# A change to a kernel

A Trainium2 kernel in Tile for eight cores. Each change is traced through the code before it is run; then its result is given, and at the end why.

## The inputs

From the reference program:

~~~python
kernel_name = 'mk_xattn_ffn_d1_seqx_r4_f7578e'
~~~

The reference program's inputs, by name, type and shape, before any split over the cores:

~~~text
x: bfloat16 [4, 512, 512]
ctx_2048: bfloat16 [4, 512, 512]
L0_ffn_Wg: bfloat16 [512, 4]
L0_ffn_bg: bfloat16 [4]
L0_ffn_W1: bfloat16 [4, 512, 2048]
L0_ffn_W2: bfloat16 [4, 2048, 512]
~~~

## The kernel

This version passes the check below. Parts that the changes do not touch are left out, as marked.

~~~python
import concourse.bass as bass
import concourse.tile as tile
from concourse import mybir
from concourse.libnrt import PhysicalAddress, get_dma_mask_from_physical, logical_to_physical_core_id
F32 = mybir.dt.float32
BF = mybir.dt.bfloat16
ALU = mybir.AluOpType
ACT = mybir.ActivationFunctionType
AX = mybir.AxisListType
GROUPS = [list(range(8))]
def input_shard_spec():
    rows = (("core_a", "core_b"), "hbm", None)
    return {
        "x": rows,
        "ctx_2048": rows,
        "L0_ffn_W1": (("core_a", "core_b"), None, None),
        "L0_ffn_W2": (("core_a", "core_b"), None, None),
    }
N_ENG = 8
def root_of(arm):
    first = arm.logical - arm.logical % 8
    phys = logical_to_physical_core_id(first, arm.node_id_4)
    pa = PhysicalAddress.from_phys(phys)
    mask, left = 0, get_dma_mask_from_physical(arm.pa.phys, phys)
    for e in reversed(range(16)):
        if (left >> e) & 1 and mask.bit_count() < N_ENG:
            mask |= 1 << e
    return pa, mask
def kernel(tc, ins, outs):
# ... lines 30 to 33 left out
    V, S, G, T = nc.vector, nc.scalar, nc.gpsimd, nc.tensor
    pid = V.partition_id()
    pid_all = nc.partition_id()
    with tc.sbuf_pool(name="const", bufs=1) as cp, \
# ... lines 38 to 40 left out
        ET = mybir.EngineType
        with tc.manual_schedule(engines={ET.PE, ET.Activation, ET.DVE, ET.Pool}):
            xt = [cp.tile([128, 512], BF, name=f"xt{t}") for t in range(2)]
            xw = [cp.tile([128, 4, 132], BF, name=f"xw{t}") for t in range(2)]
            ct = [cp.tile([128, 512], BF, name=f"ct{t}") for t in range(2)]
# ... lines 46 to 48 left out
            wgb = cp.tile([128, 4, 4], BF, name="wgb")
            nc.sync.dma_start(out=wgb[:], in_=wg.rearrange("(k p) e -> p k e", p=128))
            bgb = cp.tile([128, 4], BF, name="bgb")
            nc.sync.dma_start(out=bgb[:], in_=bg[None, :].broadcast_to([128, 4]))
            w1s = cp.tile([128, 4, 2048], BF, name="w1s")
            w2s = cp.tile([128, 16, 512], BF, name="w2s")
# ... lines 55 to 61 left out
            zero = cp.tile([128, 512], BF, name="zero")
            V.memset(zero[:], 0.0)
            eps = cp.tile([128, 1], F32, name="eps")
            V.memset(eps[:], 1e-5)
            mhalf = cp.tile([128, 1], F32, name="mhalf")
            V.memset(mhalf[:], -0.5)
            tiny = cp.tile([128, 1], F32, name="tiny")
            V.memset(tiny[:], 1e-30)
            bd64 = cp.tile([128, 128], BF, name="bd64")
# ... lines 71 to 73 left out
            lb = cp.tile([128, 1], F32, name="lb")
            V.memset(lb[:], 0.34657359027997264 * 30)
            l5 = cp.tile([128, 1], F32, name="l5")
            V.memset(l5[:], 0.34657359027997264 * 30 + 1.6094379124341003)
            c64 = cp.tile([128, 128], BF, name="c64")
# ... lines 79 to 81 left out
            oneb = cp.tile([128, 128], BF, name="oneb")
            V.memset(oneb[:], 1.0)
            diff = cp.tile([128, 128], F32, name="diff")
            G.iota(diff[:], pattern=[[1, 128]], base=0, channel_multiplier=-1, allow_small_or_imprecise_dtypes=True)
            idb = cp.tile([128, 128], BF, name="idb")
            G.tensor_scalar(out=idb[:], in0=diff[:], scalar1=0.0, scalar2=None, op0=ALU.is_equal)
            vT = cp.tile([128, 4, 4, 65], BF, name="vT")
            G.memset(vT[:, :, :, 64:65], 1.0)
            tri = cp.tile([128, 128], BF, name="tri")
            G.tensor_scalar(out=tri[:], in0=diff[:], scalar1=0.5, scalar2=None, op0=ALU.is_gt)
            idw = cp.tile([128, 4, 132], F32, name="idw")
            G.tensor_scalar(out=idw[:, :, 0:128], in0=diff[:].unsqueeze(1).broadcast_to([128, 4, 128]), scalar1=0.0,
                            scalar2=None, op0=ALU.is_equal)
            iota = cp.tile([128, 512], BF, name="iota")
            G.iota(iota[:], pattern=[[1, 512]], base=-256, channel_multiplier=0, allow_small_or_imprecise_dtypes=True)
            iotap = cp.tile([128, 4], F32, name="iotap")
            G.iota(iotap[:], pattern=[[128, 4]], base=-256, channel_multiplier=1, allow_small_or_imprecise_dtypes=True)
            h3 = cp.tile([128, 2, 4, 4], BF, name="h3")
            ntri = cp.tile([128, 4, 4], F32, name="ntri")
            sel4 = cp.tile([32, 2, 4], F32, name="sel4")
            selb = cp.tile([32, 2, 4], F32, name="selb")
            iotan = cp.tile([128, 128], BF, name="iotan")
            ntri_b = cp.tile([128, 128], BF, name="ntri_b")
            halfb = cp.tile([128, 1], BF, name="halfb")
            iotas = cp.tile([128, 128], F32, name="iotas")
            noneb = cp.tile([128, 128], BF, name="noneb")
            cid64 = cp.tile([128, 1], F32, name="cid64")
            dm2 = cp.tile([128, 64], F32, name="dm2")
            dmn = cp.tile([128, 64], F32, name="dmn")
            def pool_consts():
                G.memset(h3[:], 0.0)
                for i in range(2):
                    G.memset(hb2[:, i:i + 1], 128.0 - 256.0 * i)
                G.memset(row0[:], 0.0)
                G.memset(row0[0:1, :], 1.0)
                for i, v in enumerate((65536.0, 512.0, 8.0)):
                    G.memset(k3[:, i, :], v)
                for t in range(2):
                    G.memset(zs[t][:, 0, :], 0.0)
                G.memset(ntri[:], 0.0)
                for i in range(1, 4):
                    G.memset(ntri[:, i, 0:i], -1e-30)
                G.iota(sel4[:], pattern=[[-16, 2], [-4, 4]], base=0, channel_multiplier=1, allow_small_or_imprecise_dtypes=True)
                G.tensor_scalar(out=selb[:], in0=sel4[:], scalar1=-0.5, scalar2=None, op0=ALU.is_gt)
                G.tensor_scalar(out=sel4[:], in0=sel4[:], scalar1=3.5, scalar2=None, op0=ALU.is_lt)
                G.tensor_tensor(out=selb[:], in0=selb[:], in1=sel4[:], op=ALU.mult)
                for g in range(2):
                    G.iota(cid64[64 * g:64 * g + 64, :], pattern=[[0, 1]], base=0, channel_multiplier=1, allow_small_or_imprecise_dtypes=True)
                G.tensor_tensor(out=dmn[:], in0=idb[:, 0:64], in1=idb[:, 64:128], op=ALU.add)
                G.tensor_scalar(out=dm2[:], in0=dmn[:], scalar1=2.0, scalar2=None, op0=ALU.mult)
                G.tensor_scalar(out=dmn[:], in0=dmn[:], scalar1=-1.0, scalar2=None, op0=ALU.mult)
                G.tensor_scalar(out=ntri_b[:], in0=tri[:], scalar1=-1.0, scalar2=None, op0=ALU.mult)
                G.memset(noneb[:], -1.0)
                G.memset(halfb[:], 0.5)
                G.tensor_scalar(out=iotas[:], in0=iota[:, 256:384], scalar1=1.0 / 128, scalar2=-(2.0 ** -21), op0=ALU.mult, op1=ALU.add)
                G.tensor_scalar(out=iotan[:], in0=iota[:, 256:384], scalar1=1.0 / 128, scalar2=None, op0=ALU.mult)
            def tile_of(shape, dt, name):
                return cp.tile(shape, dt, name=name)
# ... lines 140 to 166 left out
            hbase = tile_of([128, 1], F32, "hbase")
            hb2 = tile_of([128, 2], F32, "hb2")
            row0 = tile_of([128, 128], BF, "row0")
# ... lines 170 to 181 left out
            srow = tile_of([128, 4, 256], BF, "srow")
            comb = tile_of([128, 8, 256], BF, "comb")
            def warm(tile, n, on):
                m = on.shape[-1]
                for _ in range(n):
                    T.matmul(tile[0:m, 0, :], lhsT=on, rhs=zero[0:on.shape[0], :], start=True, stop=True)
            def pse(shape, name, dt=F32):
                return ps.tile(shape, dt, name=name, tag="sm")
            def big(shape, name):
                return pb.tile(shape, F32, name=name, tag="big")
            def bn(t):
                V.bn_stats(out=st1[t][:], in_=xt[t][:])
                V.bn_aggr(out=mv1[t][:], in_=st1[t][:])
            def rstd(t):
                if t == 0:
                    S.activation(out=rs1[t][:], in_=mv1[t][:, 1:2], func=ACT.Ln, bias=eps[:])
                    S.activation(out=rs1[t][:], in_=rs1[t][:], func=ACT.Exp, scale=-0.5)
                    return
                G.tensor_scalar(out=rs1[t][:], in0=mv1[t][:, 1:2], scalar1=1e-5, scalar2=None, op0=ALU.add)
                G.tensor_tensor(out=rs1[t][:], in0=rs1[t][:], in1=mhalf[:], op=ALU.pow)
            ALL, H0, H1 = slice(0, 512), slice(0, 256), slice(256, 512)
            def sums(sq, ss, c=ALL):
                T.matmul(ss[:, c], lhsT=bd64[:], rhs=sq[:, c], start=True, stop=True)
            def ln_of(i, ss, c=ALL):
                S.activation(out=lns[i][:, c], in_=ss[:, c], func=ACT.Ln, scale=float(2.0 ** 30), bias=tiny[:])
            def exp_of(i, dst, bias, c=ALL):
                S.activation(out=dst[:, c], in_=lns[i][:, c], func=ACT.Exp, scale=-0.5, bias=bias[:])
            def center(E, t, c=ALL):
                E.tensor_scalar(out=q0[t][:, c], in0=xt[t][:, c], scalar1=mv1[t][:, 0:1], scalar2=rs1[t][:], op0=ALU.subtract, op1=ALU.mult)
            def qsq(t, c):
                V.tensor_tensor(out=sqq[t][:, c], in0=q0[t][:, c], in1=q0[t][:, c], op=ALU.mult)
            def pool_fin(dst, r, src, floor):
                G.tensor_scalar(out=r, in0=r, scalar1=floor, scalar2=None, op0=ALU.min)
                G.tensor_tensor(out=dst, in0=r, in1=src, op=ALU.mult)
            def kfin(E, t):
                if E is G:
                    return pool_fin(kn[t][:], rk[t][:], ct[t][:], 1e12)
                E.scalar_tensor_tensor(out=kn[t][:], in0=rk[t][:], scalar=1e12, in1=ct[t][:], op0=ALU.min, op1=ALU.mult)
            def qfin(E, t, c=ALL):
                if E is G:
                    return pool_fin(qn[t][:, c], rq[t][:, c], q0[t][:, c], 5e12)
                E.scalar_tensor_tensor(out=qn[t][:, c], in0=rq[t][:, c], scalar=5e12, in1=q0[t][:, c], op0=ALU.min, op1=ALU.mult)
            def trans(src, name):
                tp = pse([128, 4, 128], name, BF)
                for k in range(4):
                    T.transpose(tp[:, k, :], src[:, 128 * k:128 * k + 128], idb[:])
                return tp
            def trans_x():
                tp = pb.tile([128, 4, 256], BF, name="tpx", tag="big")
                for t in range(2):
                    for k in range(4):
                        T.transpose(tp[:, k, 128 * t:128 * t + 128], xt[t][:, 128 * k:128 * k + 128], idb[:])
                return tp
            def v_evac(t, tp):
                V.tensor_copy(out=vT[:, :, 2 * t:2 * t + 2, 0:64], in_=tp[:].rearrange("p k (h d) -> p k h d", h=2))
            def scores(u, i, n=0):
                t, qj = u // 2, 2 * (u % 2) + i
                sp = big([128, 2, 512], "sp")
                warm(sp, n, zero[:, 0:128])
                for h in range(2):
                    hs = slice(64 * h, 64 * h + 64)
                    T.matmul(sp[:, h, :], lhsT=qn[t][hs, 128 * qj:128 * qj + 128], rhs=kn[t][hs, :], start=True, stop=True)
                return sp
            def smax(u, i, sp):
                t, qj = u // 2, 2 * (u % 2) + i
                V.tensor_reduce(out=negm[:, t, qj, :], in_=sp[:], axis=AX.X, op=ALU.max, negate=True)
            def maxrow(u, E):
# ... lines 249 to 255 left out
                mt = wp.tile([128, 256], BF, name="mt")
# ... lines 257 to 261 left out
            def wtile(n=0):
                sp = big([128, 2, 2, 256], "st")
                wfill(sp, n)
                return sp
            def wfill(sp, n):
                warm(sp[:].rearrange("p h k q -> p h (k q)"), n, zero[:, 0:128])
            def weights(u, kp, mt, sp=None):
                t, qh = u // 2, u % 2
                sp = sp or wtile()
                for k in range(2):
                    kk = 128 * (2 * kp + k)
                    for h in range(2):
                        hs = slice(64 * h, 64 * h + 64)
                        T.matmul(sp[:, h, k, :], lhsT=kn[t][hs, kk:kk + 128], rhs=qn[t][hs, 256 * qh:256 * qh + 256],
                                 start=True, stop=False)
                    for h in range(2):
                        hs = slice(64 * h, 64 * h + 64)
                        T.matmul(sp[:, h, k, :], lhsT=c64[hs, :], rhs=mt[hs, :], start=False, stop=True)
                return sp
            def expo(sp):
                sm = wp.tile([128, 2, 2, 256], BF, name="smT", bufs=4)
                S.activation(out=sm[:], in_=sp[:], func=ACT.Exp)
                return sm
            def values(u, half, sm, ov):
                t = u // 2
                for n in range(8):
                    h, j, k = n // 4, n // 2 % 2, n % 2
                    T.matmul(ov[:, j, h, :], lhsT=sm[:, h, k, 128 * j:128 * j + 128],
                             rhs=vT[:, 2 * half + k, 2 * t + h, :], start=(half == 0 and n == 0), stop=(half == 1 and n == 7))
            def atts(u, ov):
                rd = wp.tile([128, 2, 2, 1], F32, name="rd")
                V.reciprocal(out=rd[:], in_=ov[:, :, :, 64:65])
                V.tensor_tensor(out=att[u][:].rearrange("p j (h d) -> p j h d", h=2), in0=ov[:, :, :, 0:64],
                                in1=rd[:].broadcast_to([128, 2, 2, 64]), op=ALU.mult)
            def rows(u, xp=None):
                t, qh = u // 2, u % 2
                xp = pse([128, 2, 132], "xp")[:] if xp is None else xp
                T.matmul(xp, lhsT=idb[:], rhs=xw[t][:, 2 * qh:2 * qh + 2, :], start=True, stop=False)
                for j in range(2):
                    T.matmul(xp[:, j, :], lhsT=att[u][:, j, :], rhs=idw[:, 2 * qh + j, :], start=False, stop=(j == 1))
                return xp
            def bn2(u, xp):
                V.bn_stats(out=st2[:, u // 2, u % 2, :], in_=xp[:, :, 0:128])
            def lsum(u, xp):
                V.tensor_reduce(out=lgp[:, u, :], in_=xp[:, :, 128:132].rearrange("p j e -> p e j"), axis=AX.X, op=ALU.add)
            def lpre(t):
                V.tensor_tensor(out=lga[:, t, :], in0=lgp[:, 2 * t, :], in1=lpx[:, t, :], op=ALU.add)
            def lpost(t):
                V.tensor_tensor(out=lga[:, t, :], in0=lgp[:, 2 * t + 1, :], in1=lga[:, t, :], op=ALU.add)
            def x1c(u, xp):
                t, qh = u // 2, u % 2
                S.copy(out=x1[:, t, 256 * qh:256 * qh + 256].rearrange("p (j c) -> p j c", j=2), in_=xp[:, :, 0:128])
            def rstd2(t):
                V.bn_aggr(out=mv2[:, t, :], in_=st2[:, t, :, :])
                S.activation(out=rs2[:, t:t + 1], in_=mv2[:, t, 1:2], func=ACT.Ln, bias=eps[:])
                S.activation(out=rs2[:, t:t + 1], in_=rs2[:, t:t + 1], func=ACT.Exp, scale=-0.5)
            def logits_x(lq):
                for t in range(2):
                    for j in range(4):
                        T.matmul(lq[:, t, 0:12], lhsT=xT[:, j, 128 * t:128 * t + 128],
                                 rhs=wg3[:, j].rearrange("p k e -> p (k e)"), start=(j == 0), stop=(j == 3))
                V.tensor_reduce(out=lpx[:], in_=lq[:, :, 0:12].rearrange("p t (k e) -> p t e k", k=3), axis=AX.X, op=ALU.add)
            def gate(t):
                lgt = lg[:, t, :]
                nmx = wp.tile([128, 1], F32, name="nmx")
                em = wp.tile([128, 4], F32, name="em")
                c1 = wp.tile([128, 4, 4], F32, name="c1")
                rk_ = wp.tile([128, 4], F32, name="rk_")
                sm = wp.tile([128, 1], F32, name="sm")
                t3 = wp.tile([128, 3, 4], F32, name="t3")
                z = zs[t]
                d4 = wp.tile([128, 4, 4], F32, name="d4")
                def pre():
                    lgt_ = lga[:, t, :]
                    V.tensor_tensor(out=d4[:], in0=lgt_.unsqueeze(1).broadcast_to([128, 4, 4]),
                                    in1=lgt_.unsqueeze(2).broadcast_to([128, 4, 4]), op=ALU.subtract)
# ... lines 338 to 344 left out
                def expg():
                    S.activation(out=em[:], in_=lgt, func=ACT.Exp, bias=nmx[:])
# ... lines 347 to 355 left out
            def mix(a, b):
                for i in range(max(len(a), len(b))):
                    for o in (a, b):
                        if i < len(o):
                            o[i]()
            def cmask(t, e):
                if t == 0:
                    return S.activation(out=cm[:, t, e, :], in_=iotas[:], func=ACT.Sign, scale=-1.0, bias=zs[t][:, 3, e:e + 1])
                V.tensor_scalar(out=cm[:, t, e, :], in0=iotan[:], scalar1=zs[t][:, 3, e:e + 1], scalar2=None, op0=ALU.is_le)
            def normed(t):
                G.tensor_scalar(out=xn[:, t, :], in0=x1[:, t, :], scalar1=mv2[:, t, 0:1], scalar2=rs2[:, t:t + 1],
                                op0=ALU.subtract, op1=ALU.mult)
# ... lines 368 to 475 left out
            atts(1, ov1)
            V.tensor_copy(out=sel[:], in_=selb[:, :, bass.ds(pid // 2, 1)].rearrange("p t o -> p (t o)"))
            V.tensor_copy(out=hbase[:], in_=hb2[:, bass.ds(pid % 2, 1)])
            w30 = weights(3, 0, mt3)
            e30 = expo(w30)
# ... lines 481 to 549 left out
            hp = pse([32, 128], "hp", BF)
            T.transpose(hp[:], h3[:].rearrange("p t e k -> p (t e k)"), idb[:])
            V.tensor_copy(out=pay[:], in_=hp[:])
            for e in range(4):
# ... lines 554 to 566 left out
        rall = cp.tile([32, 8, 128], BF, name="rall")
        xall = cp.tile([128, 8, 2, 512], BF, name="xall")
        slall = cp.tile([128, 8, 32], BF, name="slall")
        call = cp.tile([128, 8, 4], BF, name="call")
        stk = cp.tile([128, 16], F32, name="stk")
        xe = cp.tile([128, 32], BF, name="xe")
        xc = cp.tile([128, 33], BF, name="xc")
        V.memset(xc[:, 0:1], 0.0)
        offi = cp.tile([128, 12], mybir.dt.int32, name="offi")
        mine = cp.tile([128, 16], F32, name="mine")
        base = cp.tile([128, 16], F32, name="base")
        V.tensor_scalar(out=base[:], in0=hbase[:].broadcast_to([128, 16]), scalar1=-1.0, scalar2=256.0, op0=ALU.mult, op1=ALU.add)
        V.tensor_scalar(out=base[:, 0:1], in0=hbase[:], scalar1=-1.0, scalar2=128.0, op0=ALU.mult, op1=ALU.add)
        slb = cp.tile([128, 32], BF, name="slb")
        ordered = {ET.PE, ET.Activation, ET.DVE}
        with tc.collective(replica_groups=GROUPS, shared_outs=[rall[:], xall[:], slall[:], call[:]], sems=4) as cc:
# ... lines 583 to 585 left out
            cc.wait_inc(cc.sems[0], n1, acquire=[rall[:]])
            cc.wait_inc(cc.sems[3], n4, acquire=[call[:]])
            cc.wait_inc(cc.sems[1], n2, acquire=[xall[:]])
            with tc.manual_schedule(engines=ordered):
                rep = [pb.tile([128, 2, 512], F32, name=f"rep{t}", tag="big")[:, 0, :] for t in range(2)]
                for t in range(2):
                    for g in range(2):
                        T.matmul(rep[t][64 * g:64 * g + 64, :], lhsT=sel[:, t:t + 1].broadcast_to([32, 64]),
                                 rhs=rall[:, 4 * g:4 * g + 4, :].rearrange("p r f -> p (r f)"), start=True, stop=True)
                bits = (7, 13, 19)
                lo = None
                for r in range(3):
                    step = 2.0 ** -bits[r]
                    cd = wp.tile([128, 1], F32, name="cd")
                    if r == 0:
                        ind = wp.tile([128, 1], BF, name="ind")
                        V.tensor_reduce(out=cd[:], in_=call[:, :, bass.ds(pid // 2, 1)].rearrange("p r o -> p o r"), axis=AX.X, op=ALU.add)
                        V.tensor_scalar(out=ind[:], in0=cd[:], scalar1=-0.5, scalar2=None, op0=ALU.is_ge)
                        lom = lom0
                    else:
                        jd = wp.tile([128, 512], BF, name="jd")
                        V.tensor_scalar(out=jd[:], in0=rep[0], scalar1=cand[:], scalar2=None,
                                        op0=ALU.is_ge, op1=ALU.add, accum_out=cd[:])
                        ca = wp.tile([128, 1], F32, name="ca")
                        ja = wp.tile([128, 512], BF, name="ja")
                        S.activation(out=ja[:], in_=rep[1], func=ACT.Sign, scale=-1.0, bias=cand[:], accum_out=ca[:])
                        lom = wp.tile([128, 1], F32, name="lom")
                        V.tensor_scalar(out=lom[:], in0=lo[:], scalar1=-step, scalar2=None, op0=ALU.add)
                    if r == 2:
                        V.tensor_scalar(out=stk[:], in0=stk[:], scalar1=lom[:], scalar2=1.0 / step, op0=ALU.subtract, op1=ALU.mult)
                    if r < 2:
                        pre = wp.tile([128, 1], F32, name="pre")
                        V.scalar_tensor_tensor(out=pre[:], in0=cid64[:], scalar=2.0 ** -bits[r + 1], in1=lom[:],
                                               op0=ALU.mult, op1=ALU.add)
                    if r == 0:
                        cnt = ps.tile([128, 1], F32, name="cnt", tag="sm")
                        T.matmul(cnt[:], lhsT=oneb[:], rhs=ind[:], start=True, stop=True)
                        tk = ps.tile([128, 16], F32, name="tk", tag="sm")
                        for i in range(8):
                            T.matmul(tk[:, 2 * i:2 * i + 2], lhsT=rall[:, i, :], rhs=sel[:], start=True, stop=True)
                        warm(jk2, 4, ind[:].broadcast_to([128, 128]))
                    else:
                        cm_ = ps.tile([128, 64], F32, name="cm_", tag="sm")
                        T.matmul(cm_[:], lhsT=ca[:].broadcast_to([128, 128]), rhs=dmn[:], start=True, stop=False)
                        T.matmul(cm_[:], lhsT=cd[:].broadcast_to([128, 128]), rhs=dm2[:], start=False, stop=True)
                        warm(jk2, 4 if r == 1 else 2, jd[:, 0:128])
                        cnt = wp.tile([128, 1], F32, name="cntd")
                        jc = wp.tile([128, 64], BF, name="jc")
                        V.tensor_scalar(out=jc[:], in0=cm_[:], scalar1=-0.5, scalar2=None, op0=ALU.is_ge, op1=ALU.add, accum_out=cnt[:])
                    if r < 2:
                        cand = wp.tile([128, 1], F32, name="cand")
                        V.scalar_tensor_tensor(out=cand[:], in0=cnt[:], scalar=step, in1=pre[:], op0=ALU.mult, op1=ALU.add)
                        lo = wp.tile([128, 1], F32, name="lo")
                        V.scalar_tensor_tensor(out=lo[:], in0=cnt[:], scalar=step, in1=lom[:], op0=ALU.mult, op1=ALU.add)
                    if r == 1:
                        S.copy(out=stk[:], in_=tk[:])
                glu = wp.tile([128, 1], F32, name="glu")
                S.activation(out=glu[:], in_=cnt[:], func=ACT.Gelu)
                V.tensor_scalar(out=xe[:, 0:16], in0=stk[:], scalar1=-1.0, scalar2=cnt[:], op0=ALU.add, op1=ALU.is_ge)
                V.tensor_scalar(out=xe[:, 16:32], in0=stk[:], scalar1=cnt[:], scalar2=None, op0=ALU.is_ge)
                V.tensor_tensor_scan(out=xc[:, 1:33], data0=oneb[:, 0:32], data1=xe[:], initial=0.0, op0=ALU.mult, op1=ALU.add)
                dp = [None, None] + [pb.tile([128, 2, 512], F32, name=f"dp{d}", tag="big") for d in (2, 3)]
                dv = [None, None] + [p[:, 0, :] for p in dp[2:]]
                for d in (2, 3):
                    T.matmul(dv[d], lhsT=zero[:, 0:128], rhs=zero[:], start=True, stop=False)
                pc = ps.tile([128, 32], F32, name="pc", tag="sm")
                T.matmul(pc[:], lhsT=oneb[:], rhs=xc[:, 0:32], start=True, stop=False)
                T.matmul(pc[:, 0:16], lhsT=noneb[:], rhs=xc[:, 16:17].broadcast_to([128, 16]), start=False, stop=False)
                T.matmul(pc[:, 16:32], lhsT=noneb[:], rhs=xc[:, 0:16], start=False, stop=True)
                pp = ps.tile([128, 32], F32, name="pp", tag="sm")
                T.matmul(pp[:], lhsT=tri[:], rhs=xe[:], start=True, stop=False)
                T.matmul(pp[:], lhsT=oneb[:], rhs=xc[:, 0:32], start=False, stop=False)
                T.matmul(pp[:, 16:32], lhsT=ntri_b[:], rhs=xe[:, 0:16], start=False, stop=False)
                T.matmul(pp[:, 0:16], lhsT=noneb[:], rhs=xc[:, 16:17].broadcast_to([128, 16]), start=False, stop=False)
                T.matmul(pp[:, 16:32], lhsT=noneb[:], rhs=xc[:, 0:16], start=False, stop=True)
                warm(jk2, 3, xe[:])
                isin = wp.tile([128, 16], F32, name="isin")
                slot = wp.tile([128, 16], F32, name="slot")
                local = wp.tile([128, 16], F32, name="local")
                off = wp.tile([128, 12], F32, name="off")
                V.tensor_scalar(out=base[:, 2:14], in0=pc[:, 18:30], scalar1=512.0, scalar2=None, op0=ALU.min)
                V.tensor_scalar(out=slot[:], in0=pp[:, 16:32], scalar1=512.0, scalar2=None, op0=ALU.min)
                V.tensor_tensor(out=base[:, 2:14], in0=base[:, 2:14], in1=pc[:, 2:14], op=ALU.add)
                V.tensor_tensor(out=slot[:], in0=slot[:], in1=pp[:, 0:16], op=ALU.add)
                V.tensor_scalar(out=off[:], in0=base[:, 2:14], scalar1=hbase[:], scalar2=0.0, op0=ALU.add, op1=ALU.max)
                V.scalar_tensor_tensor(out=isin[:], in0=pp[:, 16:32], scalar=512.0, in1=xe[:, 16:32], op0=ALU.is_lt, op1=ALU.mult)
                V.tensor_tensor(out=local[:], in0=slot[:], in1=base[:], op=ALU.subtract)
                V.tensor_scalar(out=offi[:], in0=off[:], scalar1=384.0, scalar2=None, op0=ALU.min)
                V.tensor_tensor(out=isin[:], in0=isin[:], in1=xe[:, 0:16], op=ALU.max)
                V.scalar_tensor_tensor(out=mine[:], in0=local[:], scalar=-128.0, in1=isin[:], op0=ALU.add, op1=ALU.mult)
                dp[0:2] = [ps.tile([128, 512], F32, name=f"dp{d}", tag="sm") for d in range(2)]
                dv[0:2] = [p[:] for p in dp[0:2]]
                for d in range(2):
                    T.matmul(dv[d], lhsT=zero[:, 0:128], rhs=zero[:], start=True, stop=False)
                _, offs = nc.values_load_multi_w_load_instructions(
                    offi[0:1, :], engines=[ET.PE], min_val=0, max_val=384,
                    skip_runtime_bounds_check_because="clamped to 0..384 when computed")
                oh = cp.tile([128, 16, 256], BF, name="oh")
                fixed = {0: (128, 128), 1: (128, 256), 14: (128, 256), 15: (256, 128)}
                def onehot(c):
                    w = fixed[c][1] if c in fixed else 128
                    V.tensor_scalar(out=oh[:, c, 0:w], in0=iota[:, 256 - w:256], scalar1=mine[:, c:c + 1], scalar2=None, op0=ALU.is_equal)
                for c in (2, 0, 3, 1):
                    onehot(c)
                far = wp.tile([128, 16], F32, name="far")
                V.scalar_tensor_tensor(out=far[:], in0=slot[:], scalar=-1000.0, in1=isin[:], op0=ALU.add, op1=ALU.mult)
                V.tensor_scalar(out=slb[:, 0:16], in0=far[:], scalar1=744.0, scalar2=256.0, op0=ALU.add, op1=ALU.min)
                blk = wp.tile([128, 16], F32, name="blk")
                V.tensor_scalar(out=blk[:], in0=slot[:], scalar1=128.0, scalar2=None, op0=ALU.is_ge)
# ... lines 695 to 697 left out
        with tc.manual_schedule(engines=ordered):
            for c in range(4, 16):
                onehot(c)
            xs = cp.tile([128, 4, 256], BF, name="xs")
            def gather(c, d):
                c0, w = fixed[c] if c in fixed else (offs[c - 2], 128)
                T.matmul(dv[d][:, bass.ds(c0, w)], lhsT=xall[:, c // 2, c % 2, 128 * d:128 * d + 128], rhs=oh[:, c, 0:w],
                         start=False, stop=(c == 13))
# ... lines 706 to 711 left out
            sls = wp.tile([128, 4, 2], BF, name="sls")
            V.tensor_copy(out=sls[:], in_=own[:, :, bass.ds(pid * 2, 2)])
            sbk = wp.tile([128, 4, 2], BF, name="sbk")
            V.tensor_copy(out=sbk[:], in_=own[:, :, bass.ds(pid * 2 + 16, 2)])
            bp = pb.tile([128, 2, 512], F32, name="bp", tag="big")
            bv = bp[:].rearrange("p a (b c) -> p (a b) c", b=2)
            blki = cp.tile([128, 8], mybir.dt.int32, name="blki")
            slo = wp.tile([128, 4, 2], BF, name="slo")
            T.matmul(bp[:, 0, 0:8], lhsT=row0[:], rhs=sbk[:].rearrange("p e t -> p (e t)"), start=True, stop=True)
            V.tensor_copy(out=blki[:], in_=bp[:, 0, 0:8])
            V.scalar_tensor_tensor(out=slo[:].rearrange("p e t -> p (e t)"), in0=bp[:, 0, 0:8], scalar=-128.0,
                                   in1=sls[:].rearrange("p e t -> p (e t)"), op0=ALU.mult, op1=ALU.add)
            for d in range(4):
                for c in (10, 14, 11, 15, 12, 13):
                    gather(c, d)
                (V.tensor_copy if d % 2 == 0 else S.copy)(out=xs[:, d, :], in_=dv[d][:, 128:384])
                if d == 1:
                    for e in range(4):
                        for t in range(2):
                            T.matmul(bv[:, e, 128 * t:128 * t + 128], lhsT=slo[:, e, t:t + 1].broadcast_to([128, 128]), rhs=idb[:],
                                     start=True, stop=True)
            hT = cp.tile([128, 16, 256], BF, name="hT")
            def ffn1(g):
                hp = ps.tile([128, 2, 256], F32, name="hp", tag="sm")
                for i in range(2):
                    ht = 128 * (2 * g + i)
                    for k in range(4):
                        T.matmul(hp[:, i, :], lhsT=w1s[:, k, ht:ht + 128], rhs=xs[:, k, :], start=(k == 0), stop=(k == 3))
                S.activation(out=hT[:, 2 * g:2 * g + 2, :], in_=hp[:], func=ACT.Gelu)
            ffn1(0)
            V.tensor_copy(out=srow[:], in_=bv)
# ... lines 743 to 750 left out
        yh = [cp.tile([128, w], BF, name=f"y{i}") for i, (s, c0, w) in enumerate(parts)]
        yall = [cp.tile([128, 8, 2, 256], BF, name=f"yall{h}") for h in range(2)]
        pieces = [(0, 0, 256), (1, 0, 256), (0, 256, 256), (1, 256, 256)]
        fo = [cp.tile([128, w], BF, name=f"fo{i}") for i, (t, c0, w) in enumerate(pieces)]
        oall = [cp.tile([128, 8, w], BF, name=f"oall{i}") for i, (t, c0, w) in enumerate(pieces)]
        ns = len(parts)
        with tc.collective(replica_groups=GROUPS, sems=ns + len(pieces) + 1,
                           shared_outs=[y[:] for y in yall] + [o[:] for o in oall]) as cc:
            for i, (s, c0, w) in enumerate(parts):
                yp = ps.tile([128, w], F32, name="yp", tag="sm")
# ... lines 761 to 770 left out
            for i, (t, c0, w) in enumerate(pieces):
                yv = yall[c0 // 256][:].rearrange("p r s f -> p (r s) f")
                op = ps.tile([128, w], F32, name="op", tag="sm")
# ... lines 774 to 791 left out
            def own(eng, i):
                t, c0, w = pieces[i]
                eng.dma_start(out=ov2[:, 0, t, c0:c0 + w], in_=fo[i][:])
            def received(eng, j):
                i, p0, p1 = sends[j]
                t, c0, w = pieces[i]
                eng.dma_start(out=ov2[p0:p1, 1:8, t, c0:c0 + w], in_=oall[i][p0:p1, 1:8, :])
# ... lines 799 to 808 left out
~~~

## The check

Each version is built for the chip and then run in the instruction-level simulator with its race detector on. The run must end, and the outputs must be finite and agree with the reference within bounds. A version can fail by a data race, a semaphore race, a deadlock, NaN or inf, wrong values, a read of memory that it has not written, or a refusal by the build. The simulator fills memory that was never written with NaN and refuses most reads of bytes that still belong to an earlier tile. Tile gives a tile its slot at its first write; tiles of one tag take their slots in the order in which the code first writes them, while other ready work may be reordered; a deadlock over slots is found when the kernel is built. The race detector takes semaphore waits and drains, with what follows from them, as order. Queue order serves between TensorE's matmuls and transposes, except in the row-tile case below; on another engine it does not order a compute instruction's write after an earlier compute instruction's read, whatever the distance. It also counts as data races, when nothing orders them, two engines on one PSUM bank and 32-partition quadrant, reads included; two matmuls from different row tiles of one tiling mode into one bank and quadrant; and two Pool instructions in which different Q7 cores both read or both write the same 16 partitions, the cores being counted from each operand's start partition. A wait on an engine's compute instruction covers its earlier compute instructions. Most reads of SBUF or PSUM bytes last written under another tensor's name are refused, padding included.

## Change 1, to the kernel above

~~~diff
--- before.py
+++ after.py
@@ -3,6 +3,7 @@
 from concourse import mybir
 from concourse.libnrt import PhysicalAddress, get_dma_mask_from_physical, logical_to_physical_core_id
 F32 = mybir.dt.float32
+F16 = mybir.dt.float16
 BF = mybir.dt.bfloat16
 ALU = mybir.AluOpType
 ACT = mybir.ActivationFunctionType
@@ -106,8 +107,12 @@
             iotas = cp.tile([128, 128], F32, name="iotas")
             noneb = cp.tile([128, 128], BF, name="noneb")
             cid64 = cp.tile([128, 1], F32, name="cid64")
-            dm2 = cp.tile([128, 64], F32, name="dm2")
-            dmn = cp.tile([128, 64], F32, name="dmn")
+            dm2 = cp.tile([128, 65], F16, name="dm2")
+            dmn = cp.tile([128, 65], F16, name="dmn")
+            stp = cp.tile([128, 65], F32, name="stp")
+            iotah = cp.tile([128, 256], F16, name="iotah")
+            hb32 = cp.tile([128, 32], BF, name="hb32")
+            base = cp.tile([128, 16], F32, name="base")
             def pool_consts():
                 G.memset(h3[:], 0.0)
                 for i in range(2):
@@ -127,7 +132,12 @@
                 G.tensor_tensor(out=selb[:], in0=selb[:], in1=sel4[:], op=ALU.mult)
                 for g in range(2):
                     G.iota(cid64[64 * g:64 * g + 64, :], pattern=[[0, 1]], base=0, channel_multiplier=1, allow_small_or_imprecise_dtypes=True)
-                G.tensor_tensor(out=dmn[:], in0=idb[:, 0:64], in1=idb[:, 64:128], op=ALU.add)
+                G.memset(stp[:], 2.0 ** -13)
+                G.memset(hb32[:], 0.0)
+                G.memset(base[:], 128.0)
+                G.memset(base[:, 15:16], 256.0)
+                G.memset(dmn[:, 64:65], 0.0)
+                G.tensor_tensor(out=dmn[:, 0:64], in0=idb[:, 0:64], in1=idb[:, 64:128], op=ALU.add)
                 G.tensor_scalar(out=dm2[:], in0=dmn[:], scalar1=2.0, scalar2=None, op0=ALU.mult)
                 G.tensor_scalar(out=dmn[:], in0=dmn[:], scalar1=-1.0, scalar2=None, op0=ALU.mult)
                 G.tensor_scalar(out=ntri_b[:], in0=tri[:], scalar1=-1.0, scalar2=None, op0=ALU.mult)
@@ -476,6 +486,8 @@
             atts(1, ov1)
             V.tensor_copy(out=sel[:], in_=selb[:, :, bass.ds(pid // 2, 1)].rearrange("p t o -> p (t o)"))
             V.tensor_copy(out=hbase[:], in_=hb2[:, bass.ds(pid % 2, 1)])
+            G.tensor_scalar(out=iotah[:], in0=iota[:, 256:512], scalar1=hbase[:], scalar2=1000.0, op0=ALU.subtract, op1=ALU.subtract)
+            G.tensor_scalar(out=hb32[:, 0:16], in0=hbase[:].broadcast_to([128, 16]), scalar1=1.0 / 128, scalar2=None, op0=ALU.mult)
             w30 = weights(3, 0, mt3)
             e30 = expo(w30)
             w31 = weights(3, 1, mt3)
@@ -550,6 +562,7 @@
             hp = pse([32, 128], "hp", BF)
             T.transpose(hp[:], h3[:].rearrange("p t e k -> p (t e k)"), idb[:])
             V.tensor_copy(out=pay[:], in_=hp[:])
+            warm(jk2, 2, zero[:, 0:128])
             for e in range(4):
                 cmask(1, e)
             cn = pse([128, 4], "cn")
@@ -573,10 +586,7 @@
         xc = cp.tile([128, 33], BF, name="xc")
         V.memset(xc[:, 0:1], 0.0)
         offi = cp.tile([128, 12], mybir.dt.int32, name="offi")
-        mine = cp.tile([128, 16], F32, name="mine")
-        base = cp.tile([128, 16], F32, name="base")
-        V.tensor_scalar(out=base[:], in0=hbase[:].broadcast_to([128, 16]), scalar1=-1.0, scalar2=256.0, op0=ALU.mult, op1=ALU.add)
-        V.tensor_scalar(out=base[:, 0:1], in0=hbase[:], scalar1=-1.0, scalar2=128.0, op0=ALU.mult, op1=ALU.add)
+        far = cp.tile([128, 16], F32, name="far")
         slb = cp.tile([128, 32], BF, name="slb")
         ordered = {ET.PE, ET.Activation, ET.DVE}
         with tc.collective(replica_groups=GROUPS, shared_outs=[rall[:], xall[:], slall[:], call[:]], sems=4) as cc:
@@ -593,29 +603,38 @@
                         T.matmul(rep[t][64 * g:64 * g + 64, :], lhsT=sel[:, t:t + 1].broadcast_to([32, 64]),
                                  rhs=rall[:, 4 * g:4 * g + 4, :].rearrange("p r f -> p (r f)"), start=True, stop=True)
                 bits = (7, 13, 19)
+                dv = [None, jk2[:, 1, :], None, None]
+                def zeroed(d):
+                    T.matmul(d, lhsT=zero[:, 0:128], rhs=zero[:], start=True, stop=False)
                 lo = None
                 for r in range(3):
                     step = 2.0 ** -bits[r]
-                    cd = wp.tile([128, 1], F32, name="cd")
                     if r == 0:
+                        cd0 = wp.tile([128, 1], F32, name="cd0")
                         ind = wp.tile([128, 1], BF, name="ind")
-                        V.tensor_reduce(out=cd[:], in_=call[:, :, bass.ds(pid // 2, 1)].rearrange("p r o -> p o r"), axis=AX.X, op=ALU.add)
-                        V.tensor_scalar(out=ind[:], in0=cd[:], scalar1=-0.5, scalar2=None, op0=ALU.is_ge)
+                        V.tensor_reduce(out=cd0[:], in_=call[:, :, bass.ds(pid // 2, 1)].rearrange("p r o -> p o r"), axis=AX.X, op=ALU.add)
+                        V.tensor_scalar(out=ind[:], in0=cd0[:], scalar1=-0.5, scalar2=None, op0=ALU.is_ge)
                         lom = lom0
+                        pre = wp.tile([128, 1], F32, name="pre")[:]
                     else:
+                        cd = wp.tile([128, 1], F16, name="cd")
                         jd = wp.tile([128, 512], BF, name="jd")
                         V.tensor_scalar(out=jd[:], in0=rep[0], scalar1=cand[:], scalar2=None,
                                         op0=ALU.is_ge, op1=ALU.add, accum_out=cd[:])
-                        ca = wp.tile([128, 1], F32, name="ca")
+                        ca = wp.tile([128, 1], F16, name="ca")
                         ja = wp.tile([128, 512], BF, name="ja")
-                        S.activation(out=ja[:], in_=rep[1], func=ACT.Sign, scale=-1.0, bias=cand[:], accum_out=ca[:])
+                        with nc.allow_low_precision(reason="whole numbers of at most 512"):
+                            S.activation(out=ja[:], in_=rep[1], func=ACT.Sign, scale=-1.0, bias=cand[:], accum_out=ca[:])
+                        if r == 2:
+                            lo = wp.tile([128, 1], F32, name="lo")
+                            V.scalar_tensor_tensor(out=lo[:], in0=cid64[:], scalar=-step, in1=cand[:], op0=ALU.mult, op1=ALU.add)
                         lom = wp.tile([128, 1], F32, name="lom")
                         V.tensor_scalar(out=lom[:], in0=lo[:], scalar1=-step, scalar2=None, op0=ALU.add)
+                        pre = stp[:, 64:65]
                     if r == 2:
                         V.tensor_scalar(out=stk[:], in0=stk[:], scalar1=lom[:], scalar2=1.0 / step, op0=ALU.subtract, op1=ALU.mult)
-                    if r < 2:
-                        pre = wp.tile([128, 1], F32, name="pre")
-                        V.scalar_tensor_tensor(out=pre[:], in0=cid64[:], scalar=2.0 ** -bits[r + 1], in1=lom[:],
+                    else:
+                        V.scalar_tensor_tensor(out=pre, in0=cid64[:], scalar=2.0 ** -bits[r + 1], in1=lom[:],
                                                op0=ALU.mult, op1=ALU.add)
                     if r == 0:
                         cnt = ps.tile([128, 1], F32, name="cnt", tag="sm")
@@ -623,60 +642,59 @@
                         tk = ps.tile([128, 16], F32, name="tk", tag="sm")
                         for i in range(8):
                             T.matmul(tk[:, 2 * i:2 * i + 2], lhsT=rall[:, i, :], rhs=sel[:], start=True, stop=True)
-                        warm(jk2, 4, ind[:].broadcast_to([128, 128]))
-                    else:
-                        cm_ = ps.tile([128, 64], F32, name="cm_", tag="sm")
-                        T.matmul(cm_[:], lhsT=ca[:].broadcast_to([128, 128]), rhs=dmn[:], start=True, stop=False)
-                        T.matmul(cm_[:], lhsT=cd[:].broadcast_to([128, 128]), rhs=dm2[:], start=False, stop=True)
-                        warm(jk2, 4 if r == 1 else 2, jd[:, 0:128])
-                        cnt = wp.tile([128, 1], F32, name="cntd")
-                        jc = wp.tile([128, 64], BF, name="jc")
-                        V.tensor_scalar(out=jc[:], in0=cm_[:], scalar1=-0.5, scalar2=None, op0=ALU.is_ge, op1=ALU.add, accum_out=cnt[:])
-                    if r < 2:
+                        warm(jk2, 3, ind[:].broadcast_to([128, 128]))
                         cand = wp.tile([128, 1], F32, name="cand")
-                        V.scalar_tensor_tensor(out=cand[:], in0=cnt[:], scalar=step, in1=pre[:], op0=ALU.mult, op1=ALU.add)
+                        V.scalar_tensor_tensor(out=cand[:], in0=cnt[:], scalar=step, in1=pre, op0=ALU.mult, op1=ALU.add)
                         lo = wp.tile([128, 1], F32, name="lo")
                         V.scalar_tensor_tensor(out=lo[:], in0=cnt[:], scalar=step, in1=lom[:], op0=ALU.mult, op1=ALU.add)
-                    if r == 1:
-                        S.copy(out=stk[:], in_=tk[:])
+                    else:
+                        cm_ = ps.tile([128, 65], F32, name="cm_", tag="sm")
+                        T.matmul(cm_[:], lhsT=cd[:].broadcast_to([128, 128]), rhs=dm2[:], start=True, stop=False)
+                        T.matmul(cm_[:], lhsT=ca[:].broadcast_to([128, 128]), rhs=dmn[:], start=False, stop=True)
+                        jc = wp.tile([128, 65], F32, name="jc")
+                        if r == 1:
+                            cand = wp.tile([128, 1], F32, name="cand")
+                            V.scalar_tensor_tensor(out=jc[:], in0=cm_[:], scalar=-0.5, in1=stp[:], op0=ALU.is_ge, op1=ALU.mult,
+                                                   accum_out=cand[:])
+                            S.copy(out=stk[:], in_=tk[:])
+                            zeroed(dv[1])
+                            warm(jk2, 2, jd[:, 0:128])
+                        else:
+                            cnt = wp.tile([128, 1], F32, name="cntd")
+                            V.tensor_scalar(out=jc[:, 0:64], in0=cm_[:, 0:64], scalar1=-0.5, scalar2=None, op0=ALU.is_ge,
+                                            op1=ALU.add, accum_out=cnt[:])
                 glu = wp.tile([128, 1], F32, name="glu")
                 S.activation(out=glu[:], in_=cnt[:], func=ACT.Gelu)
                 V.tensor_scalar(out=xe[:, 0:16], in0=stk[:], scalar1=-1.0, scalar2=cnt[:], op0=ALU.add, op1=ALU.is_ge)
                 V.tensor_scalar(out=xe[:, 16:32], in0=stk[:], scalar1=cnt[:], scalar2=None, op0=ALU.is_ge)
                 V.tensor_tensor_scan(out=xc[:, 1:33], data0=oneb[:, 0:32], data1=xe[:], initial=0.0, op0=ALU.mult, op1=ALU.add)
-                dp = [None, None] + [pb.tile([128, 2, 512], F32, name=f"dp{d}", tag="big") for d in (2, 3)]
-                dv = [None, None] + [p[:, 0, :] for p in dp[2:]]
+                dp = [pb.tile([128, 2, 512], F32, name=f"dp{d}", tag="big") for d in (2, 3)]
                 for d in (2, 3):
-                    T.matmul(dv[d], lhsT=zero[:, 0:128], rhs=zero[:], start=True, stop=False)
-                pc = ps.tile([128, 32], F32, name="pc", tag="sm")
-                T.matmul(pc[:], lhsT=oneb[:], rhs=xc[:, 0:32], start=True, stop=False)
-                T.matmul(pc[:, 0:16], lhsT=noneb[:], rhs=xc[:, 16:17].broadcast_to([128, 16]), start=False, stop=False)
-                T.matmul(pc[:, 16:32], lhsT=noneb[:], rhs=xc[:, 0:16], start=False, stop=True)
-                pp = ps.tile([128, 32], F32, name="pp", tag="sm")
-                T.matmul(pp[:], lhsT=tri[:], rhs=xe[:], start=True, stop=False)
-                T.matmul(pp[:], lhsT=oneb[:], rhs=xc[:, 0:32], start=False, stop=False)
-                T.matmul(pp[:, 16:32], lhsT=ntri_b[:], rhs=xe[:, 0:16], start=False, stop=False)
-                T.matmul(pp[:, 0:16], lhsT=noneb[:], rhs=xc[:, 16:17].broadcast_to([128, 16]), start=False, stop=False)
-                T.matmul(pp[:, 16:32], lhsT=noneb[:], rhs=xc[:, 0:16], start=False, stop=True)
-                warm(jk2, 3, xe[:])
+                    dv[d] = dp[d - 2][:, 0, :]
+                    zeroed(dv[d])
+                dv[0] = ps.tile([128, 512], F32, name="dp0", tag="sm")[:]
+                zeroed(dv[0])
+                pc = dp[0][:, 1, 0:32]
+                pp = ps.tile([128, 32], F32, name="pp", tag="sm")[:]
+                T.matmul(pc, lhsT=oneb[:], rhs=hb32[:], start=True, stop=False)
+                for x in (pc, pp):
+                    T.matmul(x, lhsT=oneb[:], rhs=xc[:, 0:32], start=(x is pp), stop=False)
+                    T.matmul(x[:, 0:16], lhsT=noneb[:], rhs=xc[:, 16:17].broadcast_to([128, 16]), start=False, stop=False)
+                    T.matmul(x[:, 16:32], lhsT=noneb[:], rhs=xc[:, 0:16], start=False, stop=(x is pc))
+                T.matmul(pp, lhsT=tri[:], rhs=xe[:], start=False, stop=False)
+                T.matmul(pp[:, 16:32], lhsT=ntri_b[:], rhs=xe[:, 0:16], start=False, stop=True)
+                warm(jk2, 1, xe[:])
                 isin = wp.tile([128, 16], F32, name="isin")
                 slot = wp.tile([128, 16], F32, name="slot")
-                local = wp.tile([128, 16], F32, name="local")
-                off = wp.tile([128, 12], F32, name="off")
-                V.tensor_scalar(out=base[:, 2:14], in0=pc[:, 18:30], scalar1=512.0, scalar2=None, op0=ALU.min)
+                bt = wp.tile([128, 12], F32, name="bt")
+                V.tensor_scalar(out=bt[:], in0=pc[:, 18:30], scalar1=512.0, scalar2=None, op0=ALU.min)
+                V.scalar_tensor_tensor(out=isin[:], in0=pp[:, 16:32], scalar=512.0, in1=xe[:, 16:32], op0=ALU.is_lt, op1=ALU.mult)
                 V.tensor_scalar(out=slot[:], in0=pp[:, 16:32], scalar1=512.0, scalar2=None, op0=ALU.min)
-                V.tensor_tensor(out=base[:, 2:14], in0=base[:, 2:14], in1=pc[:, 2:14], op=ALU.add)
+                V.tensor_tensor(out=base[:, 2:14], in0=bt[:], in1=pc[:, 2:14], op=ALU.add)
                 V.tensor_tensor(out=slot[:], in0=slot[:], in1=pp[:, 0:16], op=ALU.add)
-                V.tensor_scalar(out=off[:], in0=base[:, 2:14], scalar1=hbase[:], scalar2=0.0, op0=ALU.add, op1=ALU.max)
-                V.scalar_tensor_tensor(out=isin[:], in0=pp[:, 16:32], scalar=512.0, in1=xe[:, 16:32], op0=ALU.is_lt, op1=ALU.mult)
-                V.tensor_tensor(out=local[:], in0=slot[:], in1=base[:], op=ALU.subtract)
-                V.tensor_scalar(out=offi[:], in0=off[:], scalar1=384.0, scalar2=None, op0=ALU.min)
+                V.tensor_scalar(out=offi[:], in0=base[:, 2:14], scalar1=0.0, scalar2=384.0, op0=ALU.max, op1=ALU.min)
                 V.tensor_tensor(out=isin[:], in0=isin[:], in1=xe[:, 0:16], op=ALU.max)
-                V.scalar_tensor_tensor(out=mine[:], in0=local[:], scalar=-128.0, in1=isin[:], op0=ALU.add, op1=ALU.mult)
-                dp[0:2] = [ps.tile([128, 512], F32, name=f"dp{d}", tag="sm") for d in range(2)]
-                dv[0:2] = [p[:] for p in dp[0:2]]
-                for d in range(2):
-                    T.matmul(dv[d], lhsT=zero[:, 0:128], rhs=zero[:], start=True, stop=False)
+                V.scalar_tensor_tensor(out=far[:], in0=slot[:], scalar=-1000.0, in1=isin[:], op0=ALU.add, op1=ALU.mult)
                 _, offs = nc.values_load_multi_w_load_instructions(
                     offi[0:1, :], engines=[ET.PE], min_val=0, max_val=384,
                     skip_runtime_bounds_check_because="clamped to 0..384 when computed")
@@ -684,11 +702,10 @@
                 fixed = {0: (128, 128), 1: (128, 256), 14: (128, 256), 15: (256, 128)}
                 def onehot(c):
                     w = fixed[c][1] if c in fixed else 128
-                    V.tensor_scalar(out=oh[:, c, 0:w], in0=iota[:, 256 - w:256], scalar1=mine[:, c:c + 1], scalar2=None, op0=ALU.is_equal)
-                for c in (2, 0, 3, 1):
+                    V.tensor_scalar(out=oh[:, c, 0:w], in0=iotah[:, 0:w], scalar1=base[:, c:c + 1], scalar2=far[:, c:c + 1],
+                                    op0=ALU.add, op1=ALU.is_equal)
+                for c in (0, 2, 3, 1):
                     onehot(c)
-                far = wp.tile([128, 16], F32, name="far")
-                V.scalar_tensor_tensor(out=far[:], in0=slot[:], scalar=-1000.0, in1=isin[:], op0=ALU.add, op1=ALU.mult)
                 V.tensor_scalar(out=slb[:, 0:16], in0=far[:], scalar1=744.0, scalar2=256.0, op0=ALU.add, op1=ALU.min)
                 blk = wp.tile([128, 16], F32, name="blk")
                 V.tensor_scalar(out=blk[:], in0=slot[:], scalar1=128.0, scalar2=None, op0=ALU.is_ge)
~~~

### Trace

1. Hunks in order.
- H1 adds `F16`.
- H2 makes `dm2`, `dmn` F16 with 65 columns; adds SBUF tiles `stp`, `iotah`, `hb32`; moves `base` up.
- H3 adds Pool memsets of `stp`, `hb32`, `base`, `dmn[:, 64:65]`.
- H4 adds two Pool `tensor_scalar`, writing `iotah` and `hb32[:, 0:16]`.
- H5 adds two `warm(jk2, ...)` matmuls.
- H6 drops `mine` and the Vector writes of `base`; `far` moves to `cp`.
- H7 rewrites the three rounds: `dv[1] = jk2[:, 1, :]`, `cd`/`ca` F16, `cand` of round 1 from an accumulator.
- H8 puts `pc` into `dp[0][:, 1, 0:32]`, keeps `dp0` and `pp` in tag `sm`, and rebuilds `base`, `offi`, `far`.
- H9 rewrites `onehot` over `iotah`, `base`, `far`.

2. H2/H3, first writers. `dmn[:, 64:65]` is set to 0 and `dmn[:, 0:64]` by the add, then `dm2` reads all 65 columns, then `dmn` is negated in place. All are written under their own names on all 128 partitions, each core on its own 16. Values 0, ±1, 2 are exact in fp16.

3. H4. Is `hb32` cleared after the new write? `hbase` comes from `hb2[:, bass.ds(pid % 2, 1)]`, and `hb2` is written only in `pool_consts`, so its call precedes this place, and `G.memset(hb32[:], 0.0)` with it. The Pool reads of `hbase` follow Vector's write through Tile's semaphores. Both operands are SBUF, which Pool can reach.

4. H4, values. `iota[:, 256:512]` holds 0..255, `hbase` is +128 or -128. `iotah[j] = j - hbase - 1000` lies in -1128..-617, integers below 2048 in size, exact in fp16. `hb32` is ±1 in columns 0..15 and 0 in 16..31.

5. H7, round 1. `cm_[:, 64]` is 0, so `is_ge -0.5` gives 1, times `stp[:, 64]`, which is `pre` by then. The other 64 columns give a count times 2^-13. The accumulator is therefore `cnt*step + pre`, the old `cand`. In round 2, `lo = cand - cid64 * 2^-19`; since `pre = cid64*2^-19 + lom`, that equals the old `cnt*2^-13 + lom`. Values agree.

6. H7, fp16 accumulators. `cd` counts at most 512 and `ca` lies within ±512, exact in fp16. The ScalarE one is wrapped in `nc.allow_low_precision`, the Vector one (`accum_out=cd[:]`, F16) is not. Would the build refuse the unwrapped one? No printed line shows the rule for that instruction, and the Trainium skill does not say; it stays a small open risk for H.

7. H8, `pc` and `pp`. With G the strictly-greater flags, `pc[:, 0:16]` = hbase + G_before - G_total, since `oneb` times ±1 summed over 128 partitions is ±128. `pc[:, 16:32]` = G_total + ties_before, with zero from `hb32`. `base[2:14]` is then old base + hbase, and `offi` clamps it to 0..384 as before. `pp` has the same five terms in another order.

8. H9, one-hot. The match is `j = slot + hbase - base[c]` when `isin` is 1. For c = 2: `j = slot - old base`, as before. For c = 0: `j = slot + hbase - 128`, old `slot - (128 - hbase)`. For c = 1 and 14 (w = 256): old `256 + slot - (256 - hbase) - 128`, the same. For c = 15: base 256, old `slot - 256 + hbase`, the same. With `isin` 0, `far` is 0; the left side for c = 2..13 is `j - 1000 + old base`, at most 127 - 1000 + 512, negative; fixed columns are at most 383 - 1000 + 128. No false match.

9. PSUM banks inside one tile. `pc` sits in the second 2 KiB of dp2 while `dv[2]` has the first; `dv[1]` is the second of `jk2` while `warm` writes `tile[0:m, 0, :]`, the first. The Trainium skill's PSUM page limits a start flag's clearing to the one bank it writes, so neither wipes the other.

10. H7/H8, lifetimes of PSUM tiles. `jk2` used to end at `warm(jk2, 3, xe[:])`. Now `dv[1] = jk2[:, 1, :]` is zeroed in round 1 and used by `gather(c, 1)`, last for `(10, 14, 11, 15, 12, 13)`, then read by `S.copy` to `xs[:, 1, :]`. What else needs a slot before that? `bp = pb.tile([128, 2, 512], F32, name="bp", tag="big")`, first written by `T.matmul(bp[:, 0, 0:8], lhsT=row0[:], ...)`, which stands before `for d in range(4):`.

11. Count at that first write. `dv[0]`: dp0, [128, 512] F32, 2 KiB, 1 bank; its last gathers are still to come. `dv[2]`, `dv[3]`: dp2 and dp3, each [128, 2, 512] F32, 4 KiB, 2 banks, 4 in all. `dv[1]`: `jk2`, whose second index 1 takes a 512-column fp32 matmul, so at least 2 banks. That is 7 of the 8 banks per partition. `bp` needs 2 more, 9 in total. Before the change: dp0 and dp1 (2), dp2 and dp3 (4), bp (2), exactly 8, with `jk2` finished.

12. Does the left-out definition of `jk2` matter? Whether it is of tag `big` or in a separate place, its 2 banks are its own while live, and the total stays 9. A layout with `big` at 3 slots (6 banks) and `sm` at 2 fits the printed uses: `jk2`, rep0, rep1 live together, then dp2 and dp3 take the rep slots, then `bp` takes `jk2`'s.

13. Can `bp` wait harmlessly? The block is under `tc.manual_schedule(engines=ordered)`, and `ordered` contains `ET.PE`, so PE keeps program order. The `bp` matmul must get a slot released by `jk2`, dp2 or dp3; each release needs the last gathers `gather(c, d)` with d = 1, 2 or 3, those in `for d in range(4):`, all later on PE. PE would wait on itself. The cycle closes: `bp` first write → release of a held tile → later PE gathers → behind the `bp` write.

14. Among the remaining `sm` uses, `dp0` and `pp` take two slots after `cm_` and `tk` are read, by `jc` and by `S.copy(out=stk[:], in_=tk[:])` earlier. No trouble there.

15. Weighing. The arithmetic of the one-hot and the search holds. The slot demand at `bp` exceeds PSUM on every schedule, so a slot deadlock is expected, found when the kernel is built. The unwrapped fp16 accumulator is only a possible earlier refusal. The forecast is a deadlock.

Verdict before the run: it deadlocks (chance of passing: 6 in 100).

### Result

The version deadlocked.

~~~text
concourse.bass_interp.DeadlockException: Deadlock detected!
Tile bp_974 (needed by I-977, InstMatmult from kernel.py::737) is waiting for a slot of tag 'big' of pool 'pb' (bufs=3); all of that tag's slots are held by dp2_850, dp3_851, jk2_637.
If the tiles on a line above must be live at the same time, raise bufs= for their tag or give some of them another tag.
Core 0, ins I-978, InstTensorCopy from kernel.py::738 deadlocked waiting for instruction I-977, InstMatmult from kernel.py::737 to complete in instruction I-978
Core 0, ins I-979, InstTensorScalarPtr from kernel.py::739 deadlocked waiting for instruction I-978, InstTensorCopy from kernel.py::738 to start in instruction I-979
Core 0, ins I-980, InstMatmult from kernel.py::721 deadlocked waiting for instruction I-977, InstMatmult from kernel.py::737 to start in instruction I-980
Core 0, ins I-981, InstMatmult from kernel.py::721 deadlocked waiting for instruction I-980, InstMatmult from kernel.py::721 to start in instruction I-981
Core 0, ins I-982, InstMatmult from kernel.py::721 deadlocked waiting for instruction I-980, InstMatmult from kernel.py::721 to start in instruction I-982
Core 0, ins I-984, InstMatmult from kernel.py::721 deadlocked waiting for instruction I-981, InstMatmult from concourse/k
~~~

## Trying a fix

Steps 10 to 13 found it: bp_974 (I-977) wants a 'big' slot while dp2_850, dp3_851 and jk2_637 hold all three. Only `dv[1] = jk2[:, 1, :]` is new there. `dv[1]` needs one bank, and the 'sm' slot of `pp` falls free in time.

~~~diff
--- before.py
+++ after.py
@@ -604,5 +604,5 @@
                                  rhs=rall[:, 4 * g:4 * g + 4, :].rearrange("p r f -> p (r f)"), start=True, stop=True)
                 bits = (7, 13, 19)
-                dv = [None, jk2[:, 1, :], None, None]
+                dv = [None, None, None, None]
                 def zeroed(d):
                     T.matmul(d, lhsT=zero[:, 0:128], rhs=zero[:], start=True, stop=False)
@@ -658,5 +658,4 @@
                                                    accum_out=cand[:])
                             S.copy(out=stk[:], in_=tk[:])
-                            zeroed(dv[1])
                             warm(jk2, 2, jd[:, 0:128])
                         else:
@@ -696,4 +695,6 @@
                 V.tensor_tensor(out=isin[:], in0=isin[:], in1=xe[:, 0:16], op=ALU.max)
                 V.scalar_tensor_tensor(out=far[:], in0=slot[:], scalar=-1000.0, in1=isin[:], op0=ALU.add, op1=ALU.mult)
+                dv[1] = ps.tile([128, 512], F32, name="dp1", tag="sm")[:]
+                zeroed(dv[1])
                 _, offs = nc.values_load_multi_w_load_instructions(
                     offi[0:1, :], engines=[ET.PE], min_val=0, max_val=384,
~~~

`jk2` now ends at `warm(jk2, 1, xe[:])`, so `bp` can take its slot. `dp1` waits only for the Vector reads of `pp`, which need no later TensorE work, and `dp0` with `dp1` hold two 'sm' slots during the gathers as before the change. The bank total is again 8. The remaining risk is a race or wrong value that the build failure hid, as in the fp16 accumulators; the traced arithmetic makes that the smaller weight. Chance of passing: 82 in 100.

The patched version passed the check.

The run confirms that the build's slot deadlock is gone and that no race or wrong value stood behind it; the patched version was not run on a chip. The patch cures the fault. It gives up one part of the change, the use of `jk2`'s second bank for `dv[1]`, whose zeroing now waits for the reads of `pp`. The second banks of `dp2` and `dp3` are another place, for `bp`.

## Why change 1 failed

Tile frees a slot only after the last use of its tile, and `tc.manual_schedule` with `ET.PE` in `ordered` keeps TensorE in program order. A first write on TensorE must therefore not need a slot whose release waits for later TensorE work. The rule follows from the message and the code. Before the change, the last printed use of `jk2` was `warm(jk2, 3, xe[:])`, ahead of `bp`, which left `bp` a slot.

On a chip. The build stops while the instructions are being ordered, so no program exists and nothing reaches a chip.

The trace in hindsight. The forecast was right, and step 13 decided it: "PE would wait on itself" is the reported cycle, with step 10 supplying `jk2`'s longer life.

Step 12 guessed at the unprinted pool sizes, "`big` at 3 slots (6 banks) and `sm` at 2"; the message confirms the 3, and the 2 remains unprinted. The count of 9 banks against 8, made in step 11, holds, but what the message reports is the 3 slots of the tag.

Step 6's doubt about `accum_out=cd[:]` in F16 is settled: the patched version passed with that line unchanged. The same pass covers the values argued in steps 5, 7 and 8 as far as the check goes. Steps 1 and 5 place round 1's accumulated `cand` under H7; it stands in H8, which changes nothing in the argument.

To carry over. When a change gives a PSUM tile a new late use, count the live tiles of its tag against `bufs` at each later first write, and check whether the instructions that free a slot come after that write on an engine held in program order.
